# A change to a kernel

A Trainium2 kernel in raw Bass. Each change is traced through the code before it is run; then its result is given, and at the end why.

## The inputs

From the reference program:

~~~python
kernel_name = 'mk_adj_resnorm_d1_adj_r2_06c082'
_drawn_inputs = setup_inputs
def setup_inputs(seed: int=0):
    np.random.seed(seed)
    _w = jnp.asarray
    def _rec_inputs():
        import jax
        import jax.numpy as jnp
        _gk = jax.random.key(seed)
        x = -0.0002928 + 1 * jax.random.normal(jax.random.fold_in(_gk, 1), (8, 2048, 128), jnp.float32)
        _a = jax.random.bernoulli(jax.random.fold_in(_gk, 2), 0.0078125, (8, 2048, 2048))
        _a = jnp.logical_or(_a, jnp.eye(2048, dtype=bool))
        _af = _a.astype(jnp.float32)
        _af = _af * jax.random.uniform(jax.random.fold_in(_gk, 3), (8, 2048, 2048), jnp.float32, 0.05, 1)
        adj = _af
        return (x, adj)
    x, adj = _rec_inputs()
    def _L0_gnn_setup():
        import jax, jax.numpy as jnp
        import numpy as np
        ALPHA = 0.2
        MLP_ALPHA = 0.01
        EPS = 1e-05
        def leaky(x, a):
            return jnp.where(x >= 0, x, a * x)
        key = jax.random.key(seed)
        ks = jax.random.split(key, 12)
        B, N, FIN, FOUT, K = (4, 2048, 128, 128, 64)
        s = 0.05
        return {'h': jax.random.normal(ks[0], (B, N, FIN), jnp.float32), 'adj': jax.random.uniform(ks[1], (B, N, N), jnp.float32), 'W': jax.random.normal(ks[2], (FIN, FOUT), jnp.float32) * s, 'a': jax.random.normal(ks[3], (FOUT, 1), jnp.float32) * s, 'ln_g': jnp.ones((FOUT,), jnp.float32), 'ln_b': jnp.zeros((FOUT,), jnp.float32), 'W1': jax.random.normal(ks[4], (FOUT, FOUT), jnp.float32) * s, 'b1': jnp.zeros((FOUT,), jnp.float32), 'W2': jax.random.normal(ks[5], (FOUT, FOUT), jnp.float32) * s, 'b2': jnp.zeros((FOUT,), jnp.float32), 'W3': jax.random.normal(ks[6], (FOUT, FOUT), jnp.float32) * s, 'b3': jnp.zeros((FOUT,), jnp.float32), 'k': K}
    _L0_gnn_all = _L0_gnn_setup()
    _L0_gnn_in = {k: v for k, v in _L0_gnn_all.items() if k in ('W', 'a', 'ln_g', 'ln_b', 'W1', 'b1', 'W2', 'b2', 'W3', 'b3')}
    del _L0_gnn_all
    return {'x': x, 'adj': adj, 'L0_gnn_W': _L0_gnn_in['W'], 'L0_gnn_a': _L0_gnn_in['a'], 'L0_gnn_ln_g': _L0_gnn_in['ln_g'], 'L0_gnn_ln_b': _L0_gnn_in['ln_b'], 'L0_gnn_W1': _L0_gnn_in['W1'], 'L0_gnn_b1': _L0_gnn_in['b1'], 'L0_gnn_W2': _L0_gnn_in['W2'], 'L0_gnn_b2': _L0_gnn_in['b2'], 'L0_gnn_W3': _L0_gnn_in['W3'], 'L0_gnn_b3': _L0_gnn_in['b3']}
def setup_inputs(seed=0):
    import zlib
    import numpy as np
    out = dict(_drawn_inputs(seed))
    spreads = {'L0_gnn_ln_g': (1.0, 0.2),
     'L0_gnn_ln_b': (0.0, 0.1),
     'L0_gnn_b1': (0.0, 0.1),
     'L0_gnn_b2': (0.0, 0.1),
     'L0_gnn_b3': (0.0, 0.1)}
    factors = {'adj': 6.205, 'L0_gnn_a': 5.857}
    for name, (base, spread) in spreads.items():
        noise = np.random.default_rng([zlib.crc32(name.encode()), seed]).standard_normal(out[name].shape)
        drawn = base * np.exp(spread * noise) if base else spread * noise
        out[name] = jnp.asarray(drawn.astype(out[name].dtype))
    for name, factor in factors.items():
        out[name] = (out[name] * factor).astype(out[name].dtype)
    return out
~~~

## The kernel

This version passes the check below.

~~~python
import concourse.bass as bass
from concourse import mybir
from contextlib import ExitStack
B, N, F, BLK = 8, 2048, 128, 64
P = 128
TG = 4
ROWS = TG * P
GROUPS = B * N // ROWS
GPB = N // ROWS
BG = ROWS // BLK
EPS = 1e-5
SLOPE_E, SLOPE = 0.2, 0.01
FIRST, LAST = -3, GROUPS + 3
LOOP_FROM, LOOP_TO = 5, 29
class Group:
    def __init__(self, i, k):
        self.i, self.k = i, k
    def __add__(self, d):
        return Group(self.i, self.k + d)
    def __sub__(self, d):
        return Group(self.i, self.k - d)
    def real(self):
        return not isinstance(self.i, int) or 0 <= 4 * self.i + self.k < GROUPS
    def ring(self, size):
        return self.k % size
    def batch(self):
        return self.i + self.k // GPB
    def done(self, per=1):
        return self.i * (4 * per) + (self.k + 1) * per
    def dma_done(self, dmas=1):
        return (self.i + self.k // 4 + 1) * (16 * dmas)
def wait(eng, sem, group, per=1):
    if isinstance(group.i, int) and group.done(per) <= 0:
        return
    eng.wait_ge(sem, group.done(per))
def slots(eng, slot, late=0):
    for n in range(FIRST, LOOP_FROM - late):
        slot(Group(0, n))
    with eng.Fori(LOOP_FROM // 4, LOOP_TO // 4) as i:
        for k in range(4):
            slot(Group(i, LOOP_FROM % 4 + k - late))
    for n in range(LOOP_TO - late, LAST + 1):
        slot(Group(0, n))
def program(nc, x, adj, W, a, ln_g, ln_b, W1, b1, W2, b2, W3, b3, out):
    f32, bf16 = mybir.dt.float32, mybir.dt.bfloat16
    ALU, ACT, AX = mybir.AluOpType, mybir.ActivationFunctionType, mybir.AxisListType
    ctx = ExitStack()
    with ctx:
        def sb(name, shape, dt=f32):
            return ctx.enter_context(nc.sbuf_tensor(name, shape, dt))
        def ps(name, shape, dt=f32):
            return ctx.enter_context(nc.psum_tensor(name, shape, dt))
        def sem(name):
            return ctx.enter_context(nc.semaphore(name))
        W_sb, W1_sb, W2_sb, W3_sb = (sb(f"{n}_sb", [P, F]) for n in ("W", "W1", "W2", "W3"))
        a_sb, b1_sb, b2_sb = (sb(f"{n}_sb", [P, 1]) for n in ("a", "b1", "b2"))
        g_bc, b_bc, b3_bc = (sb(f"{n}_bc", [P, F]) for n in ("g", "b", "b3"))
        WT = sb("WT", [P, F])
        WW1 = sb("WW1", [P, F])
        wa_bc = sb("wa_bc", [P, F])
        a_wide = sb("a_wide", [P, P])
        Wc, W3c, b3c = sb("Wc", [P, F]), sb("W3c", [P, F]), sb("b3c", [P, F])
        wmean = sb("wmean", [P, 3])
        ident = sb("ident", [P, P])
        ones_f = sb("ones_f", [P, P])
        ones = sb("ones", [P, P], bf16)
        b3_hi, b3_mid, b3_lo = (sb(f"b3_{n}", [P, F], bf16) for n in ("hi", "mid", "lo"))
        b3_rest, b3_rest2 = sb("b3_rest", [P, F]), sb("b3_rest2", [P, F])
        b3_rows = sb("b3_rows", [P, TG, F], bf16)
        b3_sel = sb("b3_sel", [P, F])
        b3_sel2 = sb("b3_sel2", [P, F])
        eps = sb("eps", [P, 1])
        xt = [sb(f"x{i}", [P, TG, F]) for i in range(4)]
        at = [sb(f"adj{i}", [P, TG, BLK]) for i in range(4)]
        xw = [sb(f"xw{i}", [P, TG, F]) for i in range(2)]
        e_x = [sb(f"e_x{i}", [P, TG]) for i in range(2)]
        e_lk = [sb(f"e_lk{i}", [P, TG]) for i in range(2)]
        score = [sb(f"score{i}", [P, TG, BLK]) for i in range(2)]
        smax = [sb(f"smax{i}", [P, TG]) for i in range(2)]
        prob = [sb(f"prob{i}", [P, TG, BLK]) for i in range(2)]
        psum_ = [sb(f"probsum{i}", [P, TG]) for i in range(2)]
        pinv = [sb(f"probinv{i}", [P, TG]) for i in range(2)]
        pT = [sb(f"pT{i}", [P, TG, 2, BLK]) for i in range(2)]
        sx = [sb(f"sx{i}", [P, ROWS]) for i in range(2)]
        y1 = [sb(f"y1_{i}", [P, ROWS]) for i in range(2)]
        y2 = [sb(f"y2_{i}", [P, ROWS]) for i in range(2)]
        up1 = [sb(f"up1_{i}", [P, ROWS]) for i in range(2)]
        up2 = [sb(f"up2_{i}", [P, ROWS]) for i in range(2)]
        b1_up, b2_up = sb("b1_up", [P, 1]), sb("b2_up", [P, 1])
        b1_s, b2_s, b2_all, b2_wide = sb("b1_s", [P, 1]), sb("b2_s", [P, 1]), sb("b2_all", [P, 1]), sb("b2_wide", [P, P])
        junk = sb("junk", [P, 2, TG, F])
        ssq = [sb(f"ssq{i}", [P, TG]) for i in range(2)]
        u = [sb(f"u{i}", [P, TG, F]) for i in range(4)]
        t1 = [sb(f"t{i}", [P, TG, F]) for i in range(2)]
        r = [sb(f"r{i}", [P, TG, F]) for i in range(2)]
        stats = sb("stats", [P, 2, TG, 6])
        mv = [sb(f"mv{i}", [P, TG, 2]) for i in range(2)]
        o = [sb(f"o{i}", [P, TG, F]) for i in range(4)]
        small = lambda n: [[sb(f"{n}{j}{i}", [P, TG]) for i in range(2)] for j in range(2)]
        var, lnv, y0, y0sq, corr, rstd = (small(n) for n in ("var", "lnv", "y0_", "y0sq", "corr", "rstd"))
        nmr = [sb(f"nmr{i}", [P, TG]) for i in range(2)]
        pt_ps = [ps(f"pt_ps{i}", [P, 512]) for i in range(2)]
        sx_ps, y1_ps, y2_ps = ps("sx_ps", [P, 512]), ps("y1_ps", [P, 512]), ps("y2_ps", [P, 512])
        z_ps = [ps(f"z_ps{i}", [P, TG, F]) for i in range(2)]
        w_loaded = sem("w_loaded")
        const_made = sem("const_made")
        setup_pe = sem("setup_pe")
        setup_dve = sem("setup_dve")
        x_loaded = [sem(f"x_loaded{i}") for i in range(4)]
        adj_loaded = [sem(f"adj_loaded{i}") for i in range(4)]
        stored = [sem(f"stored{i}") for i in range(4)]
        xw_made = sem("xw_made")
        e_summed = sem("e_summed")
        e_made = sem("e_made")
        scaled = sem("scaled")
        max_made = sem("max_made")
        shifted = sem("shifted")
        exp_made = sem("exp_made")
        sum_made = sem("sum_made")
        inv_made = sem("inv_made")
        prob_made = sem("prob_made")
        transposed = sem("transposed")
        pT_made = sem("pT_made")
        sx_done = sem("sx_done")
        sx_made = sem("sx_made")
        l1_done = sem("l1_done")
        up1_made = sem("up1_made")
        up2_made = sem("up2_made")
        y1_made = sem("y1_made")
        l2_done = sem("l2_done")
        y2_made = sem("y2_made")
        z_done = sem("z_done")
        ssq_made = sem("ssq_made")
        u_made = sem("u_made")
        t_made = sem("t_made")
        r_made = sem("r_made")
        stats_made = sem("stats_made")
        mv_made = sem("mv_made")
        var_made, ln_made, y0_made, sq_made, corr_made, rstd_made = (
            [sem(f"{n}{j}") for j in range(2)]
            for n in ("var_made", "ln_made", "y0_made", "sq_made", "corr_made", "rstd_made"))
        nmr_made = sem("nmr_made")
        o_made = sem("o_made")
        x_flat = x.rearrange("b n f -> (b n) f")
        out_flat = out.rearrange("b n f -> (b n) f")
        def rows_of(flat, g):
            return bass.AP(tensor=flat.tensor, offset=g.i * (4 * ROWS * F) + g.k * (ROWS * F),
                           ap=[[F, P], [P * F, TG], [1, F]])
        def blocks_of(g, t):
            step = BLK * (N + 1)
            return bass.AP(tensor=adj.tensor, offset=g.batch() * (N * N) + ((g.k % GPB) * BG + t) * step,
                           ap=[[N, BLK], [2 * step, TG], [1, BLK]])
        def wide(v):
            return v[:, :].rearrange("p (s o) -> p s o", o=1).broadcast_to([P, TG, BLK])
        def each_tile(v):
            return v[:, :].rearrange("p (o f) -> p o f", o=1).broadcast_to([P, TG, F])
        block = ctx.enter_context(nc.Block())
        @block.sync
        def _(sync):
            def load(g):
                if not g.real():
                    return
                wait(sync, sx_done, g - 4)
                wait(sync, u_made, g - 4)
                sync.dma_start(xt[g.ring(4)][:, :, :], rows_of(x_flat, g)).then_inc(x_loaded[g.ring(4)], 16)
                wait(sync, scaled, g - 4)
                for t in range(2):
                    sync.dma_start(at[g.ring(4)][BLK * t:BLK * t + BLK, :, :],
                                   blocks_of(g, t)).then_inc(adj_loaded[g.ring(4)], 16)
            def slot(n):
                load(n + 4)
                g = n - 4
                if g.real():
                    wait(sync, o_made, g)
                    sync.dma_start(rows_of(out_flat, g), o[g.ring(4)][:, :, :]).then_inc(stored[g.ring(4)], 16)
            load(Group(0, 0))
            weights = [(W_sb, W), (a_sb, a), (W1_sb, W1), (W3_sb, W3), (W2_sb, W2)]
            for dst, src in weights:
                sync.dma_start(dst[:, :], src[:, :]).then_inc(w_loaded, 16)
            for dst, src in ((b1_sb, b1), (b2_sb, b2)):
                sync.dma_start(dst[:, :], src.rearrange("(p o) -> p o", o=1)).then_inc(w_loaded, 16)
            for dst, src in ((g_bc, ln_g), (b_bc, ln_b), (b3_bc, b3)):
                sync.dma_start(dst[:, :], src.rearrange("(o f) -> o f", o=1).broadcast_to([P, F])).then_inc(w_loaded, 16)
            slots(sync, slot, late=1)
            for k in range(4):
                sync.wait_ge(stored[k], 16 * (GROUPS // 4))
        @block.gpsimd
        def _(pool):
            pool.memset(ident[:, :], 0.0).then_inc(const_made, 1)
            pool.memset(ones_f[:, :], 1.0).then_inc(const_made, 1)
            pool.wait_ge(const_made, 1)
            pool.affine_select(out=ident[:, :], in_=ident[:, :], compare_op=ALU.not_equal, fill=1.0,
                               base=0, pattern=[[-1, P]], channel_multiplier=1).then_inc(const_made, 1)
            pool.memset(ones[:, :], 1.0).then_inc(const_made, 1)
            pool.memset(eps[:, :], EPS).then_inc(const_made, 1)
            pool.memset(b3_rows[:, :, :], 0.0).then_inc(const_made, 1)
            for i in range(2):
                pool.memset(pT[i][:, :, :, :], 0.0).then_inc(const_made, 1)
            pool.wait_ge(setup_dve, 3)
            def slot(n):
                g = n - 4
                if g.real():
                    wait(pool, r_made, g)
                    if not isinstance(g.i, int) or g.k >= 4:
                        pool.wait_ge(stored[g.ring(4)], (g - 4).dma_done())
                g = n + 1
                if g.real():
                    wait(pool, inv_made, g)
                    wait(pool, exp_made, g)
                    pool.tensor_tensor(prob[g.ring(2)][:, :, :], prob[g.ring(2)][:, :, :],
                                       wide(pinv[g.ring(2)]), ALU.mult).then_inc(prob_made, 1)
                g = n + 2
                if g.real():
                    pool.wait_ge(adj_loaded[g.ring(4)], g.dma_done(2))
                    wait(pool, e_made, g)
                    wait(pool, exp_made, g - 2)
                    pool.tensor_tensor(score[g.ring(2)][:, :, :], at[g.ring(4)][:, :, :],
                                       wide(e_lk[g.ring(2)]), ALU.mult).then_inc(scaled, 1)
                g = n + 3
                if g.real():
                    pool.wait_ge(x_loaded[g.ring(4)], g.dma_done())
                    wait(pool, e_summed, g - 2)
                    pool.tensor_tensor(xw[g.ring(2)][:, :, :], xt[g.ring(4)][:, :, :], each_tile(wa_bc),
                                       ALU.mult).then_inc(xw_made, 1)
                g = n + 2
                if g.real():
                    wait(pool, max_made, g)
                    wait(pool, scaled, g)
                    pool.tensor_tensor(score[g.ring(2)][:, :, :], score[g.ring(2)][:, :, :],
                                       wide(smax[g.ring(2)]), ALU.subtract).then_inc(shifted, 1)
                g = n - 4
                if g.real():
                    pool.wait_ge(const_made, 8)
                    wait(pool, rstd_made[1], g)
                    wait(pool, nmr_made, g)
                    for s in range(TG):
                        last = pool.tensor_scalar(o[g.ring(4)][:, s, :], r[g.ring(2)][:, s, :],
                                                  rstd[1][g.ring(2)][:, s:s + 1], nmr[g.ring(2)][:, s:s + 1],
                                                  op0=ALU.mult, op1=ALU.add)
                    last.then_inc(o_made, 1)
            slots(pool, slot)
        @block.vector
        def _(dve):
            dve.wait_ge(w_loaded, 16 * 10)
            dve.wait_ge(const_made, 8)
            V = nc.vector
            V.tensor_scalar(a_wide[:, :], ones_f[:, :], a_sb[:, 0:1], None, op0=ALU.mult).then_inc(setup_dve, 1)
            dve.wait_ge(setup_pe, 1)
            V.tensor_copy(WT[:, :], sx_ps[:, 0:P]).then_inc(setup_dve, 1)
            dve.wait_ge(setup_pe, 2)
            V.tensor_copy(wa_bc[:, :], y1_ps[:, 0:F]).then_inc(setup_dve, 1)
            dve.wait_ge(setup_pe, 3)
            V.tensor_copy(WW1[:, :], y2_ps[:, 0:F]).then_inc(setup_dve, 1)
            done = 4
            for j, (src, dst) in enumerate(((W_sb, Wc), (W3_sb, W3c), (b3_bc, b3c))):
                V.tensor_reduce(wmean[:, j:j + 1], src[:, :], op=ALU.add, axis=AX.X).then_inc(setup_dve, 1)
                dve.wait_ge(setup_dve, done + 1)
                V.tensor_scalar(wmean[:, j:j + 1], wmean[:, j:j + 1], 1.0 / F, None, op0=ALU.mult).then_inc(setup_dve, 1)
                dve.wait_ge(setup_dve, done + 2)
                V.tensor_scalar(dst[:, :], src[:, :], wmean[:, j:j + 1], None, op0=ALU.subtract).then_inc(setup_dve, 1)
                done += 3
            def then(instruction):
                nonlocal done
                instruction.then_inc(setup_dve, 1)
                done += 1
                dve.wait_ge(setup_dve, done)
            then(V.tensor_scalar(b1_up[:, :], b1_sb[:, :], 1 - SLOPE, None, op0=ALU.mult))
            then(V.tensor_scalar(b1_s[:, :], b1_sb[:, :], SLOPE, None, op0=ALU.mult))
            dve.wait_ge(setup_pe, 4)
            then(V.tensor_tensor(b2_all[:, :], b2_sb[:, :], y1_ps[:, F:F + 1], ALU.add))
            then(V.tensor_scalar(b2_up[:, :], b2_all[:, :], 1 - SLOPE, None, op0=ALU.mult))
            then(V.tensor_scalar(b2_s[:, :], b2_all[:, :], SLOPE, None, op0=ALU.mult))
            then(V.tensor_scalar(b2_wide[:, :], ones_f[:, :], b2_s[:, 0:1], None, op0=ALU.mult))
            dve.wait_ge(setup_pe, 5)
            then(V.tensor_tensor(b3c[:, :], b3c[:, :], y2_ps[:, F:2 * F], ALU.add))
            then(V.tensor_copy(b3_hi[:, :], b3c[:, :]))
            then(V.tensor_tensor(b3_rest[:, :], b3c[:, :], b3_hi[:, :], ALU.subtract))
            then(V.tensor_copy(b3_mid[:, :], b3_rest[:, :]))
            then(V.tensor_tensor(b3_rest2[:, :], b3_rest[:, :], b3_mid[:, :], ALU.subtract))
            then(V.tensor_copy(b3_lo[:, :], b3_rest2[:, :]))
            then(V.tensor_scalar(b3_sel[:, :], b3_hi[:, :], ident[:, 0:1], None, op0=ALU.mult))
            then(V.scalar_tensor_tensor(b3_sel2[:, :], b3_mid[:, :], ident[:, 1:2], b3_sel[:, :], op0=ALU.mult, op1=ALU.add))
            then(V.scalar_tensor_tensor(b3_sel[:, :], b3_lo[:, :], ident[:, 2:3], b3_sel2[:, :], op0=ALU.mult, op1=ALU.add))
            V.tensor_copy(b3_rows[:, :, :], each_tile(b3_sel)).then_inc(setup_dve, 1)
            def newton(j, g, step):
                q = g.ring(2)
                if step == 0:
                    wait(dve, y0_made[j], g)
                    V.tensor_tensor(y0sq[j][q][:, :], y0[j][q][:, :], y0[j][q][:, :], ALU.mult).then_inc(sq_made[j], 1)
                elif step == 1:
                    wait(dve, sq_made[j], g)
                    V.scalar_tensor_tensor(corr[j][q][:, :], y0sq[j][q][:, :], -0.5, var[j][q][:, :],
                                           op0=ALU.mult, op1=ALU.mult).then_inc(corr_made[j], 1)
                else:
                    wait(dve, corr_made[j], g)
                    V.scalar_tensor_tensor(rstd[j][q][:, :], corr[j][q][:, :], 1.5, y0[j][q][:, :],
                                           op0=ALU.add, op1=ALU.mult).then_inc(rstd_made[j], 1)
            def leaky(dst, src_ps, up):
                return V.scalar_tensor_tensor(dst[:, :], src_ps[:, :], SLOPE, up[:, :], op0=ALU.mult, op1=ALU.add)
            def slot(n):
                up, cur, prev, n1, n2 = n + 1, n, n - 1, n - 3, n - 4
                front, ahead = n + 2, n + 3
                if up.real():
                    q = up.ring(2)
                    wait(dve, exp_made, up)
                    V.tensor_reduce(psum_[q][:, :], prob[q][:, :, :], op=ALU.add, axis=AX.X).then_inc(sum_made, 1)
                if n1.real():
                    q = n1.ring(2)
                    wait(dve, ssq_made, n1, TG)
                    V.tensor_scalar(var[0][q][:, :], ssq[q][:, :], 1.0 / F, EPS, op0=ALU.mult,
                                    op1=ALU.add).then_inc(var_made[0], 1)
                    newton(0, n1, 0)
                if up.real():
                    q = up.ring(2)
                    wait(dve, sum_made, up)
                    V.reciprocal(pinv[q][:, :], psum_[q][:, :]).then_inc(inv_made, 1)
                if n1.real():
                    wait(dve, var_made[0], n1)
                    newton(0, n1, 1)
                if n2.real():
                    newton(1, n2, 0)
                if n1.real():
                    newton(0, n1, 2)
                if n2.real():
                    newton(1, n2, 1)
                if cur.real():
                    dve.wait_ge(x_loaded[cur.ring(4)], cur.dma_done())
                    wait(dve, r_made, cur - 4)
                    V.tensor_tensor(u[cur.ring(4)][:, :, :], xt[cur.ring(4)][:, :, :], each_tile(b_bc),
                                    ALU.add).then_inc(u_made, 1)
                if n2.real():
                    newton(1, n2, 2)
                if n1.real():
                    q = n1.ring(2)
                    wait(dve, rstd_made[0], n1)
                    wait(dve, r_made, n1 - 2)
                    for s in range(TG):
                        last = V.scalar_tensor_tensor(t1[q][:, s, :], z_ps[q][:, s, :], rstd[0][q][:, s:s + 1],
                                                      g_bc[:, :], op0=ALU.mult, op1=ALU.mult)
                    last.then_inc(t_made, 1)
                if prev.real():
                    q = prev.ring(2)
                    wait(dve, up2_made, prev)
                    wait(dve, z_done, prev - 2)
                    leaky(y2[q], y2_ps, up2[q]).then_inc(y2_made, 1)
                if n2.real():
                    q = n2.ring(2)
                    wait(dve, rstd_made[1], n2)
                    V.scalar_tensor_tensor(nmr[q][:, :], mv[q][:, :, 0], -1.0, rstd[1][q][:, :],
                                           op0=ALU.mult, op1=ALU.mult).then_inc(nmr_made, 1)
                if n1.real():
                    q = n1.ring(2)
                    wait(dve, t_made, n1)
                    wait(dve, u_made, n1)
                    wait(dve, o_made, n1 - 2)
                    V.tensor_tensor(r[q][:, :, :], t1[q][:, :, :], u[n1.ring(4)][:, :, :], ALU.add).then_inc(r_made, 1)
                if n1.real():
                    q = n1.ring(2)
                    wait(dve, r_made, n1)
                    wait(dve, mv_made, n1 - 2)
                    for s in range(TG):
                        last = V.bn_stats(stats[:, q, s, :], r[q][:, s, :])
                    last.then_inc(stats_made, 1)
                if front.real():
                    q = front.ring(2)
                    wait(dve, scaled, front)
                    wait(dve, shifted, front - 2)
                    V.tensor_reduce(smax[q][:, :], score[q][:, :, :], op=ALU.max, axis=AX.X).then_inc(max_made, 1)
                if cur.real():
                    q = cur.ring(2)
                    wait(dve, up1_made, cur)
                    wait(dve, l2_done, cur - 2)
                    leaky(y1[q], y1_ps, up1[q]).then_inc(y1_made, 1)
                if ahead.real():
                    q = ahead.ring(2)
                    wait(dve, e_summed, ahead)
                    wait(dve, scaled, ahead - 2)
                    V.scalar_tensor_tensor(e_lk[q][:, :], e_x[q][:, :], SLOPE_E, e_x[q][:, :],
                                           op0=ALU.mult, op1=ALU.max).then_inc(e_made, 1)
                if n1.real():
                    q = n1.ring(2)
                    dve.wait_ge(const_made, 8)
                    wait(dve, stats_made, n1)
                    wait(dve, nmr_made, n1 - 2)
                    for s in range(TG):
                        last = V.bn_aggr(mv[q][:, s, :], stats[:, q, s, :])
                    last.then_inc(mv_made, 1)
                    wait(dve, mv_made, n1)
                    V.tensor_scalar(var[1][q][:, :], mv[q][:, :, 1], EPS, None, op0=ALU.add).then_inc(var_made[1], 1)
            slots(dve, slot)
        @block.scalar
        def _(act):
            S = nc.scalar
            act.preload_act_table_set("natural_log_exp_and_others")
            act.wait_ge(w_loaded, 16 * 10)
            act.wait_ge(const_made, 8)
            act.wait_ge(setup_dve, 19)
            def root(j, g):
                q = g.ring(2)
                wait(act, var_made[j], g)
                S.activation(lnv[j][q][:, :], var[j][q][:, :], ACT.Ln).then_inc(ln_made[j], 1)
            def root_exp(j, g):
                q = g.ring(2)
                wait(act, ln_made[j], g)
                if j == 0:
                    wait(act, rstd_made[j], g - 2)
                S.activation(y0[j][q][:, :], lnv[j][q][:, :], ACT.Exp, scale=-0.5).then_inc(y0_made[j], 1)
            def squares(g, tiles):
                q = g.ring(2)
                wait(act, z_done, g)
                wait(act, var_made[0], g - 2)
                for s in tiles:
                    wait(act, ssq_made, g - 2, TG)
                    S.activation(junk[:, q, s, :], z_ps[q][:, s, :], ACT.Square,
                                 accum_out=ssq[q][:, s:s + 1]).then_inc(ssq_made, 1)
            def slot(n):
                front, up, prev, back, n2 = n + 2, n + 1, n - 1, n - 2, n - 4
                if n2.real():
                    root(1, n2)
                if back.real():
                    squares(back, (0, 1))
                if n2.real():
                    root_exp(1, n2)
                if n.real():
                    q = n.ring(2)
                    wait(act, sx_done, n)
                    wait(act, z_done, n - 2)
                    S.activation(sx[q][:, :], sx_ps[:, :], ACT.Copy).then_inc(sx_made, 1)
                if back.real():
                    squares(back, (2,))
                if prev.real():
                    q = prev.ring(2)
                    wait(act, l2_done, prev)
                    wait(act, y2_made, prev - 2)
                    S.activation(up2[q][:, :], y2_ps[:, :], ACT.Relu, bias=b2_up[:, 0:1],
                                 scale=1 - SLOPE).then_inc(up2_made, 1)
                if up.real():
                    q = up.ring(2)
                    wait(act, transposed, up)
                    wait(act, sx_done, up - 2)
                    for half in range(2):
                        for t in range(2):
                            last = S.activation(
                                pT[q][BLK * t:BLK * t + BLK, half:TG:2, t, :],
                                pt_ps[q][BLK * half:BLK * half + BLK, 0:2 * P].rearrange(
                                    "p (h t i) -> p h t i", h=2, t=2)[:, :, t, :], ACT.Copy)
                    last.then_inc(pT_made, 1)
                ahead = n + 3
                if ahead.real():
                    q = ahead.ring(2)
                    wait(act, xw_made, ahead)
                    wait(act, e_made, ahead - 2)
                    for s in range(TG):
                        last = S.activation(xw[q][:, s, :], xw[q][:, s, :], ACT.Identity, accum_out=e_x[q][:, s:s + 1])
                    last.then_inc(e_summed, 1)
                if n.real():
                    q = n.ring(2)
                    wait(act, l1_done, n)
                    wait(act, y1_made, n - 2)
                    S.activation(up1[q][:, :], y1_ps[:, :], ACT.Relu, bias=b1_up[:, 0:1],
                                 scale=1 - SLOPE).then_inc(up1_made, 1)
                if back.real():
                    squares(back, (3,))
                    q = back.ring(2)
                    wait(act, ssq_made, back, TG)
                    S.activation(lnv[0][q][:, :], ssq[q][:, :], ACT.Ln, scale=1.0 / F, bias=eps[:, 0:1]).then_inc(ln_made[0], 1)
                if front.real():
                    q = front.ring(2)
                    wait(act, shifted, front)
                    wait(act, transposed, front - 2)
                    S.activation(prob[q][:, :, :], score[q][:, :, :], ACT.Exp).then_inc(exp_made, 1)
                if back.real():
                    root_exp(0, back)
            slots(act, slot)
        @block.tensor
        def _(pe):
            T = nc.tensor
            pe.wait_ge(w_loaded, 16 * 10)
            pe.wait_ge(const_made, 3)
            T.transpose(sx_ps[:, 0:P], W_sb[:, :], ident[:, :]).then_inc(setup_pe, 1)
            pe.wait_ge(setup_dve, 2)
            T.matmul(y1_ps[:, 0:F], a_wide[:, :], WT[:, :], start=True, stop=True).then_inc(setup_pe, 1)
            T.matmul(y2_ps[:, 0:F], WT[:, :], W1_sb[:, :], start=True, stop=True).then_inc(setup_pe, 1)
            pe.wait_ge(setup_dve, 15)
            T.matmul(y1_ps[:, F:F + 1], W2_sb[:, :], b1_s[:, :], start=True, stop=True).then_inc(setup_pe, 1)
            pe.wait_ge(setup_dve, 19)
            T.matmul(y2_ps[:, F:2 * F], b2_wide[:, :], W3c[:, :], start=True, stop=True).then_inc(setup_pe, 1)
            def layer(out_ps, weights, rhs):
                return T.matmul(out_ps[:, :], weights[:, :], rhs[:, :], start=True, stop=True)
            def slot(n):
                up, prev = n + 1, n - 1
                if n.real():
                    q = n.ring(2)
                    wait(pe, pT_made, n)
                    pe.wait_ge(x_loaded[n.ring(4)], n.dma_done())
                    wait(pe, sx_made, n - 1)
                    if isinstance(n.i, int) and n.k == 0:
                        pe.wait_ge(setup_dve, 29)
                    for s in range(TG):
                        last = T.matmul(sx_ps[:, s * P:(s + 1) * P], xt[n.ring(4)][:, s, :],
                                        pT[q][:, s, :, :].rearrange("p t i -> p (t i)"), start=True, stop=True)
                    last.then_inc(sx_done, 1)
                if prev.real():
                    wait(pe, y1_made, prev)
                    wait(pe, y2_made, prev - 1)
                    layer(y2_ps, W2_sb, y1[prev.ring(2)]).then_inc(l2_done, 1)
                if up.real():
                    q = up.ring(2)
                    wait(pe, prob_made, up)
                    wait(pe, pT_made, up - 2)
                    for h in range(2):
                        last = T.transpose(pt_ps[q][:, h * P:(h + 1) * P],
                                           prob[q][:, 2 * h:2 * h + 2, :].rearrange("p t j -> p (t j)"), ident[:, :])
                    last.then_inc(transposed, 1)
                if n.real():
                    wait(pe, sx_made, n)
                    wait(pe, y1_made, n - 1)
                    layer(y1_ps, WW1, sx[n.ring(2)]).then_inc(l1_done, 1)
                if prev.real():
                    q = prev.ring(2)
                    wait(pe, t_made, prev - 2)
                    T.matmul(z_ps[q][:, :, :].rearrange("p s f -> p (s f)"), ones[:, :],
                             b3_rows[:, :, :].rearrange("p s f -> p (s f)"), start=True, stop=False)
                    for s in range(TG):
                        T.matmul(z_ps[q][:, s, :], sx[q][:, s * P:(s + 1) * P], Wc[:, :], start=False, stop=False)
                    wait(pe, y2_made, prev)
                    for s in range(TG):
                        last = T.matmul(z_ps[q][:, s, :], y2[q][:, s * P:(s + 1) * P], W3c[:, :], start=False,
                                        stop=s == TG - 1)
                    last.then_inc(z_done, 1)
            slots(pe, slot)
_NAMES = ["x", "adj"] + ["L0_gnn_" + n for n in ("W", "a", "ln_g", "ln_b", "W1", "b1", "W2", "b2", "W3", "b3")]
def kernel(**inputs):
    import numpy as np
    import concourse.bacc as bacc
    from concourse.bass_utils import run_bass_kernel_spmd
    nc = bacc.Bacc("TRN2", target_bir_lowering=False, num_devices=1)
    arrays, args = {}, []
    for name in _NAMES:
        array = np.ascontiguousarray(inputs[name])
        arrays[f"in_{name}"] = array
        args.append(nc.dram_tensor(f"in_{name}", array.shape, mybir.dt.from_np(array.dtype), kind="ExternalInput").ap())
    args.append(nc.dram_tensor("out", (B, N, F), mybir.dt.float32, kind="ExternalOutput").ap())
    program(nc, *args)
    done = run_bass_kernel_spmd(nc, [arrays], core_ids=[0])
    return done.results[0]["out"]
~~~

## The check

Each version is built for the chip and then run in the instruction-level simulator with its race detector on. The run must end, and the outputs must be finite and agree with the reference within bounds. A version can fail by a data race, a semaphore race, a deadlock, NaN or inf, wrong values, a read of memory that it has not written, or a refusal by the build. The simulator fills memory that was never written with NaN and refuses most reads of bytes that still belong to an earlier tile.

## Change 1, to the kernel above

~~~diff
--- before.py
+++ after.py
@@ -57,6 +57,7 @@
         g_bc, b_bc, b3_bc = (sb(f"{n}_bc", [P, F]) for n in ("g", "b", "b3"))
         WT = sb("WT", [P, F])
         WW1 = sb("WW1", [P, F])
+        W2T, W23 = sb("W2T", [P, F]), sb("W23", [P, F])
         wa_bc = sb("wa_bc", [P, F])
         a_wide = sb("a_wide", [P, P])
         Wc, W3c, b3c = sb("Wc", [P, F]), sb("W3c", [P, F]), sb("b3c", [P, F])
@@ -85,7 +86,6 @@
         y1 = [sb(f"y1_{i}", [P, ROWS]) for i in range(2)]
         y2 = [sb(f"y2_{i}", [P, ROWS]) for i in range(2)]
         up1 = [sb(f"up1_{i}", [P, ROWS]) for i in range(2)]
-        up2 = [sb(f"up2_{i}", [P, ROWS]) for i in range(2)]
         b1_up, b2_up = sb("b1_up", [P, 1]), sb("b2_up", [P, 1])
         b1_s, b2_s, b2_all, b2_wide = sb("b1_s", [P, 1]), sb("b2_s", [P, 1]), sb("b2_all", [P, 1]), sb("b2_wide", [P, P])
         junk = sb("junk", [P, 2, TG, F])
@@ -106,6 +106,7 @@
         const_made = sem("const_made")
         setup_pe = sem("setup_pe")
         setup_dve = sem("setup_dve")
+        setup_w2 = sem("setup_w2")
         x_loaded = [sem(f"x_loaded{i}") for i in range(4)]
         adj_loaded = [sem(f"adj_loaded{i}") for i in range(4)]
         stored = [sem(f"stored{i}") for i in range(4)]
@@ -125,7 +126,6 @@
         sx_made = sem("sx_made")
         l1_done = sem("l1_done")
         up1_made = sem("up1_made")
-        up2_made = sem("up2_made")
         y1_made = sem("y1_made")
         l2_done = sem("l2_done")
         y2_made = sem("y2_made")
@@ -247,6 +247,7 @@
             V.tensor_scalar(a_wide[:, :], ones_f[:, :], a_sb[:, 0:1], None, op0=ALU.mult).then_inc(setup_dve, 1)
             dve.wait_ge(setup_pe, 1)
             V.tensor_copy(WT[:, :], sx_ps[:, 0:P]).then_inc(setup_dve, 1)
+            V.tensor_copy(W2T[:, :], sx_ps[:, P:2 * P]).then_inc(setup_w2, 1)
             dve.wait_ge(setup_pe, 2)
             V.tensor_copy(wa_bc[:, :], y1_ps[:, 0:F]).then_inc(setup_dve, 1)
             dve.wait_ge(setup_pe, 3)
@@ -282,6 +283,8 @@
             then(V.scalar_tensor_tensor(b3_sel2[:, :], b3_mid[:, :], ident[:, 1:2], b3_sel[:, :], op0=ALU.mult, op1=ALU.add))
             then(V.scalar_tensor_tensor(b3_sel[:, :], b3_lo[:, :], ident[:, 2:3], b3_sel2[:, :], op0=ALU.mult, op1=ALU.add))
             V.tensor_copy(b3_rows[:, :, :], each_tile(b3_sel)).then_inc(setup_dve, 1)
+            dve.wait_ge(setup_pe, 6)
+            V.tensor_scalar(W23[:, :], z_ps[0][:, 0, :], SLOPE, None, op0=ALU.mult).then_inc(setup_dve, 1)
             def newton(j, g, step):
                 q = g.ring(2)
                 if step == 0:
@@ -295,8 +298,6 @@
                     wait(dve, corr_made[j], g)
                     V.scalar_tensor_tensor(rstd[j][q][:, :], corr[j][q][:, :], 1.5, y0[j][q][:, :],
                                            op0=ALU.add, op1=ALU.mult).then_inc(rstd_made[j], 1)
-            def leaky(dst, src_ps, up):
-                return V.scalar_tensor_tensor(dst[:, :], src_ps[:, :], SLOPE, up[:, :], op0=ALU.mult, op1=ALU.add)
             def slot(n):
                 up, cur, prev, n1, n2 = n + 1, n, n - 1, n - 3, n - 4
                 front, ahead = n + 2, n + 3
@@ -338,11 +339,6 @@
                         last = V.scalar_tensor_tensor(t1[q][:, s, :], z_ps[q][:, s, :], rstd[0][q][:, s:s + 1],
                                                       g_bc[:, :], op0=ALU.mult, op1=ALU.mult)
                     last.then_inc(t_made, 1)
-                if prev.real():
-                    q = prev.ring(2)
-                    wait(dve, up2_made, prev)
-                    wait(dve, z_done, prev - 2)
-                    leaky(y2[q], y2_ps, up2[q]).then_inc(y2_made, 1)
                 if n2.real():
                     q = n2.ring(2)
                     wait(dve, rstd_made[1], n2)
@@ -369,8 +365,9 @@
                 if cur.real():
                     q = cur.ring(2)
                     wait(dve, up1_made, cur)
-                    wait(dve, l2_done, cur - 2)
-                    leaky(y1[q], y1_ps, up1[q]).then_inc(y1_made, 1)
+                    wait(dve, z_done, cur - 2)
+                    V.scalar_tensor_tensor(y1[q][:, :], y1_ps[:, :], SLOPE, up1[q][:, :],
+                                           op0=ALU.mult, op1=ALU.add).then_inc(y1_made, 1)
                 if ahead.real():
                     q = ahead.ring(2)
                     wait(dve, e_summed, ahead)
@@ -431,9 +428,9 @@
                 if prev.real():
                     q = prev.ring(2)
                     wait(act, l2_done, prev)
-                    wait(act, y2_made, prev - 2)
-                    S.activation(up2[q][:, :], y2_ps[:, :], ACT.Relu, bias=b2_up[:, 0:1],
-                                 scale=1 - SLOPE).then_inc(up2_made, 1)
+                    wait(act, z_done, prev - 2)
+                    S.activation(y2[q][:, :], y2_ps[:, :], ACT.Relu, bias=b2_up[:, 0:1],
+                                 scale=1 - SLOPE).then_inc(y2_made, 1)
                 if up.real():
                     q = up.ring(2)
                     wait(act, transposed, up)
@@ -477,7 +474,8 @@
             T = nc.tensor
             pe.wait_ge(w_loaded, 16 * 10)
             pe.wait_ge(const_made, 3)
-            T.transpose(sx_ps[:, 0:P], W_sb[:, :], ident[:, :]).then_inc(setup_pe, 1)
+            T.transpose(sx_ps[:, 0:P], W_sb[:, :], ident[:, :])
+            T.transpose(sx_ps[:, P:2 * P], W2_sb[:, :], ident[:, :]).then_inc(setup_pe, 1)
             pe.wait_ge(setup_dve, 2)
             T.matmul(y1_ps[:, 0:F], a_wide[:, :], WT[:, :], start=True, stop=True).then_inc(setup_pe, 1)
             T.matmul(y2_ps[:, 0:F], WT[:, :], W1_sb[:, :], start=True, stop=True).then_inc(setup_pe, 1)
@@ -485,6 +483,8 @@
             T.matmul(y1_ps[:, F:F + 1], W2_sb[:, :], b1_s[:, :], start=True, stop=True).then_inc(setup_pe, 1)
             pe.wait_ge(setup_dve, 19)
             T.matmul(y2_ps[:, F:2 * F], b2_wide[:, :], W3c[:, :], start=True, stop=True).then_inc(setup_pe, 1)
+            pe.wait_ge(setup_w2, 1)
+            T.matmul(z_ps[0][:, 0, :], W2T[:, :], W3c[:, :], start=True, stop=True).then_inc(setup_pe, 1)
             def layer(out_ps, weights, rhs):
                 return T.matmul(out_ps[:, :], weights[:, :], rhs[:, :], start=True, stop=True)
             def slot(n):
@@ -495,7 +495,7 @@
                     pe.wait_ge(x_loaded[n.ring(4)], n.dma_done())
                     wait(pe, sx_made, n - 1)
                     if isinstance(n.i, int) and n.k == 0:
-                        pe.wait_ge(setup_dve, 29)
+                        pe.wait_ge(setup_dve, 30)
                     for s in range(TG):
                         last = T.matmul(sx_ps[:, s * P:(s + 1) * P], xt[n.ring(4)][:, s, :],
                                         pT[q][:, s, :, :].rearrange("p t i -> p (t i)"), start=True, stop=True)
@@ -504,6 +504,10 @@
                     wait(pe, y1_made, prev)
                     wait(pe, y2_made, prev - 1)
                     layer(y2_ps, W2_sb, y1[prev.ring(2)]).then_inc(l2_done, 1)
+                if n.real():
+                    wait(pe, sx_made, n)
+                    wait(pe, y1_made, n - 1)
+                    layer(y1_ps, WW1, sx[n.ring(2)]).then_inc(l1_done, 1)
                 if up.real():
                     q = up.ring(2)
                     wait(pe, prob_made, up)
@@ -512,10 +516,6 @@
                         last = T.transpose(pt_ps[q][:, h * P:(h + 1) * P],
                                            prob[q][:, 2 * h:2 * h + 2, :].rearrange("p t j -> p (t j)"), ident[:, :])
                     last.then_inc(transposed, 1)
-                if n.real():
-                    wait(pe, sx_made, n)
-                    wait(pe, y1_made, n - 1)
-                    layer(y1_ps, WW1, sx[n.ring(2)]).then_inc(l1_done, 1)
                 if prev.real():
                     q = prev.ring(2)
                     wait(pe, t_made, prev - 2)
@@ -523,6 +523,8 @@
                              b3_rows[:, :, :].rearrange("p s f -> p (s f)"), start=True, stop=False)
                     for s in range(TG):
                         T.matmul(z_ps[q][:, s, :], sx[q][:, s * P:(s + 1) * P], Wc[:, :], start=False, stop=False)
+                    for s in range(TG):
+                        T.matmul(z_ps[q][:, s, :], y1[q][:, s * P:(s + 1) * P], W23[:, :], start=False, stop=False)
                     wait(pe, y2_made, prev)
                     for s in range(TG):
                         last = T.matmul(z_ps[q][:, s, :], y2[q][:, s * P:(s + 1) * P], W3c[:, :], start=False,
~~~

### Trace

1. The diff, hunk by hunk.
 - It allocates `W2T` and `W23` ([128,128] f32 each) and drops the two `up2` tiles.
 - Semaphore `setup_w2` is added and `up2_made` removed.
 - DVE setup gains a copy of `sx_ps[:, P:2 * P]` into `W2T` (+1 `setup_w2`), and `W23` from `z_ps[0][:, 0, :]` (after `setup_pe` 6, +1 `setup_dve`).
 - DVE slot: `leaky` and the y2 block go, and y1 waits on `z_done` of `cur - 2` instead of `l2_done`.
 - ACT writes `y2[q]` directly from `y2_ps`, waits on `z_done` of `prev - 2` and increments `y2_made`.
 - PE setup gets a second transpose into the `sx_ps` bank and a matmul into the `z_ps[0]` bank.
 - PE slot 0 waits for `setup_dve` 30; layer 1 moves ahead of the transposes; z gains four matmuls of `y1` by `W23`.

2. Space and names. `up2` held 2 × 2048 bytes per partition and the new tiles take 2 × 512, so SBUF use shrinks. PSUM stays at seven banks. No printed line still names `up2`, `up2_made` or `leaky`.

3. Is the algebra unchanged? Before, y2 = 0.01·y2_ps + relu(0.99·y2_ps + b2_up), and z added y2 @ W3c. Now y2 is the relu term alone. The missing term is 0.01·(y1 @ W2) @ W3c = y1 @ (0.01·W2 @ W3c). TensorE computes `lhsT.T @ rhs`, so the setup matmul with lhsT `W2T` gives W2 @ W3c, and `SLOPE` scales it into `W23`, input feature on partitions. The z matmul's lhsT is `y1[q]` [feature, token] and its rhs is `W23`, which gives [token, feature]. The constant 0.01·b2_all @ W3c was already in `b3c` through `b2_wide`. The values agree up to rounding.

4. Setup counts. `setup_dve`: a_wide 1, WT 2, wa_bc 3, WW1 4, nine in the mean loop to 13, b1_up 14, b1_s 15, b2_all 16, b2_up 17, b2_s 18, b2_wide 19, b3c 20, and on to b3_sel 28, b3_rows 29, W23 30. The W2T copy uses `setup_w2`, so `done = 4` and all later counts hold, and 30 is exact. `setup_pe`: the first transpose carries no increment and the second carries 1; then 2, 3, 4, 5, and the new matmul makes 6. By the Trainium skill's TensorE page matmuls complete in program order, so count 1 covers both transposes.

5. Could setup wait in a ring? DVE's wait for 6 follows `b3_rows` (29). PE's sixth operation needs `setup_dve` 19 and `setup_w2` 1, both issued earlier on DVE, and PE meets the wait for 30 only in slot 0. The chain is acyclic.

6. PSUM in setup. The W2T copy reads `sx_ps` after `setup_pe` 1. PE next writes that bank in slot 0, behind `pe.wait_ge(setup_w2, 1)`. Meanwhile PE writes `y1_ps` and `y2_ps`, which are other banks. `W23` reads `z_ps[0]`, and PE rewrites that bank in slot 1, after 30. VectorE may read f32 from PSUM, and each new DVE op has one PSUM input. The sixth matmul reads `W3c`, count 13, covered by the wait for 19.

7. Accumulation bits. The PSUM page says a `first_mm` matmul clears the whole bank's bits on the quadrants it writes. Slot 1's `ones` matmul with `start=True` spans all 512 columns of `z_ps[q]`, so the setup product in columns 0–127 is overwritten. The y1 matmuls have `start=False` and add. The last y2 matmul keeps the only stop.

8. `y2[q]`. ACT in slot n writes group n-1 after `wait(act, z_done, prev - 2)`, so the z matmuls of group n-3, the last readers of that slot, are done. At n=1 and n=2 the group is negative and `wait` returns; the buffer is fresh. PE reads y2 after `wait(pe, y2_made, prev)`. In `y2_ps` the sole slot reader is now ACT, and layer 2 waits `y2_made` of `prev - 1` before overwriting it. The removed DVE waits guarded only the removed y2 write and read.

9. `y1[q]`. It now has two readers, layer 2 and z. Both lie before `z_done` of the same group on PE: for group g, layer 2 and z are both in slot g+1. DVE writing y1(g+2) waits for `z_done` g, which covers both. In slot n z reads ring (n-1)%2, whose `y1_made` PE waited for at layer 2; DVE may be writing ring n%2. In the loop, i=1, k=1 gives `z_done` ≥ 4, that is group 3 = 5-2. Order holds.

10. Layer 1 moved. It keeps `sx_made` n and `y1_made` n-1. `y1_made` follows `up1_made` on DVE, so both readers of `y1_ps` are finished. In slot 0 the wait for 30 covers DVE's setup reads of `y1_ps` and its write of `WW1`.

11. Does some other write lose an ordering it borrowed? DVE's `t1` reads `z_ps` behind `rstd_made[0]`, which derives from ACT's squares and so from `z_done`. `rstd[1]` and `nmr` rewrites follow `o_made` of the previous slot. `pinv` of n+1 follows `exp_made` n+1, for which ACT waited `transposed` n-1, which needed `prob_made` n-1. `up1` rewrites wait `y1_made`. `var[1]` follows `y0_made[1]`. None rests on a removed wait.

12. Is there a cycle in slot n? PE: sx(n) needs `pT_made` n (ACT slot n-1); layer 2(n-1) needs y1(n-1) (DVE slot n-1); layer 1(n) needs ACT's sx copy, which needs sx(n) and `z_done` n-2 (PE slot n-1); transposes(n+1) need Pool's prob, then `inv_made` n+1 early in DVE slot n; z(n-1) needs `t_made` n-3 and ACT's y2(n-1), which sits after the sx copy and needs only layer 2(n-1). ACT's pT(n+1) needs the transposes, now behind layer 1, but layer 1's waits are met earlier in ACT's order. DVE's y1(n) needs up1(n), behind ACT's e sums (Pool xw n+3, which needs `e_summed` n+1). Pool's shift needs max(n+2), before y1 on DVE. No edge turns back.

13. Ends. At slot 32, n is not real and prev=31: layer 2 and z run for the last group, with `y2_made` 32 from ACT slot 32. Slot 0 has no prev. Each of 32 groups increments `z_done` and `y2_made` once.

14. Forecast. No fault was found. The riskiest new access is z reading `y1[q]` late in the slot while DVE prepares the next group of that ring; `wait(dve, z_done, cur - 2)` closes it. Precision changes only by f32 rounding. The version should pass.

Verdict before the run: it passes the check (chance of passing: 92 in 100).

### Result

The version passed the check.

## Why change 1 passed

A near version failed with a data race:

~~~text
PsumBankConflict: PSUM bank conflict (core 0): DVE READ(y2_ps) and the earlier PE WRITE(y2_ps) both use PSUM bank 4, partitions 0-31, and nothing orders them: the earlier instruction is PE instruction #7 and engine DVE is only synchronized with PE instructions through #6.
Prior Instruction I-1941 :  PE Matmult wait:S[setup_w2]>=1 out=[dt.float32@y2_ps_set+256:[[512, 128], [1, 128]]] in=[dt.float32@W3c_set:[[128, 128], [1, 128]], dt.float32@W2T_set:[[128, 128], [1, 128]]] start_tensor_calc=True stop_tensor_calc=True tile_size=(128, 128) tile_position=(0, 0)  update:S[setup_pe]++1
[cut]
~~~

From that version to this one:

~~~diff
--- before.py
+++ after.py
@@ -285,5 +285,5 @@
             V.tensor_copy(b3_rows[:, :, :], each_tile(b3_sel)).then_inc(setup_dve, 1)
             dve.wait_ge(setup_pe, 6)
-            V.tensor_scalar(W23[:, :], y2_ps[:, 2 * F:3 * F], SLOPE, None, op0=ALU.mult).then_inc(setup_dve, 1)
+            V.tensor_scalar(W23[:, :], z_ps[0][:, 0, :], SLOPE, None, op0=ALU.mult).then_inc(setup_dve, 1)
             def newton(j, g, step):
                 q = g.ring(2)
@@ -485,5 +485,5 @@
             T.matmul(y2_ps[:, F:2 * F], b2_wide[:, :], W3c[:, :], start=True, stop=True).then_inc(setup_pe, 1)
             pe.wait_ge(setup_w2, 1)
-            T.matmul(y2_ps[:, 2 * F:3 * F], W2T[:, :], W3c[:, :], start=True, stop=True).then_inc(setup_pe, 1)
+            T.matmul(z_ps[0][:, 0, :], W2T[:, :], W3c[:, :], start=True, stop=True).then_inc(setup_pe, 1)
             def layer(out_ps, weights, rhs):
                 return T.matmul(out_ps[:, :], weights[:, :], rhs[:, :], start=True, stop=True)
~~~

The likeliest place to break is the setup product for `W23`. TensorE issues it once `pe.wait_ge(setup_w2, 1)` is met, and that count orders nothing DVE does later. Around that time DVE may still be executing `then(V.tensor_tensor(b3c[:, :], b3c[:, :], y2_ps[:, F:2 * F], ALU.add))`, released by `dve.wait_ge(setup_pe, 5)`.

The near version wrote the product to `y2_ps[:, 2 * F:3 * F]`: other columns, same bank 4. The message prints that matmul as I-1941, PE instruction #7, and says DVE is synchronized only through #6. The first transpose carries no increment, so #6 is `setup_pe` 5. The DVE read is therefore very likely the `b3c` add; the text is cut before the reader's own line.

Here the product goes to `z_ps[0][:, 0, :]`. No earlier instruction touches that bank, its only setup reader stands behind `dve.wait_ge(setup_pe, 6)`, and its next writer, in slot 1, stands behind `pe.wait_ge(setup_dve, 30)`.

The deciding rule comes from the message and the Trainium skill's PSUM page: two engines must be ordered per bank and quadrant, disjoint columns included. By that page the near version risks `PSUM_COLLISION` on a chip (not run).

The trace in hindsight. The forecast was right. Step 6 decided the setup bank: it placed the product in `z_ps[0]` and ordered its read and rewrite. It never paired the product with DVE's `b3c` read of `y2_ps`, the hazard the near version met, and step 14 named `y1[q]` as riskiest instead.

False words:
- Step 6, "`W3c`, count 13": `W3c` is count 10; 13 is `b3c`. The wait for 19 covers both.
- Step 6, "The sixth matmul": two transposes and four matmuls precede it, so it is the fifth matmul.
- Step 5, "PE's sixth operation": it is PE's seventh instruction and sixth increment.
- Step 12, "needs only layer 2(n-1)": `wait(act, z_done, prev - 2)` is needed too, already met.

The pass settles the simulator doubts on `y1`, `y2` and the moved layer 1.

To carry over. When a setup matmul is added, check its PSUM bank, not its columns, against other engines' reads released by earlier semaphore counts; a free bank, with its read and next write ordered, closes the conflict.
